# A change to a kernel

A Trainium2 kernel in raw Bass. Each change is traced through the code before it is run; then its result is given, and at the end why.

## The inputs

From the reference program:

~~~python
kernel_name = 'mk_xattn_ffn_d4_seqx_r8_9af2fc'
~~~

The reference program's inputs, by name, type and shape:

~~~text
x: float32 [16, 256, 128]
ctx_512: float32 [16, 1601, 64]
L0_xattn_Wk: float32 [128, 128]
L0_xattn_bk: float32 [128]
L0_xattn_Wq: float32 [128, 128]
L0_xattn_bq: float32 [128]
L0_xattn_Wv: float32 [128, 128]
L0_xattn_bv: float32 [128]
L0_xattn_Wck: float32 [64, 128]
L0_xattn_bck: float32 [128]
L0_xattn_Wcq: float32 [128, 128]
L0_xattn_bcq: float32 [128]
L0_xattn_Wcv: float32 [64, 128]
L0_xattn_bcv: float32 [128]
L0_xattn_Wp: float32 [128, 128]
L0_xattn_bp: float32 [128]
L0_ffn_hasher_w: float32 [32, 128]
L0_ffn_keys: float32 [32, 32]
L0_ffn_values_down: float32 [32, 128, 32]
L0_ffn_values_up: float32 [32, 32, 128]
L0_ffn_scale: float32 [1]
L1_xattn_Wq: float32 [128, 128]
L1_xattn_Wkv: float32 [256, 64]
L1_xattn_Wo: float32 [128, 128]
L1_ffn_w1: float32 [512, 128]
L1_ffn_conv_w: float32 [512, 1, 3]
L1_ffn_conv_b: float32 [512]
L1_ffn_w2: float32 [128, 512]
L2_xattn_ln1_g: float32 [128]
L2_xattn_ln1_b: float32 [128]
L2_xattn_ln2_g: float32 [128]
L2_xattn_ln2_b: float32 [128]
L2_xattn_a1_wq: float32 [16, 128, 32]
L2_xattn_a1_wk: float32 [16, 128, 32]
L2_xattn_a1_wv: float32 [16, 128, 32]
L2_xattn_a1_li1_w: float32 [512, 128]
L2_xattn_a1_li1_b: float32 [128]
L2_xattn_a1_lnx_g: float32 [128]
L2_xattn_a1_lnx_b: float32 [128]
L2_xattn_a1_lny_g: float32 [128]
L2_xattn_a1_lny_b: float32 [128]
L2_xattn_a1_ln3_g: float32 [128]
L2_xattn_a1_ln3_b: float32 [128]
L2_xattn_a1_li2_w: float32 [128, 512]
L2_xattn_a1_li2_b: float32 [512]
L2_xattn_a1_li3_w: float32 [512, 128]
L2_xattn_a1_li3_b: float32 [128]
L2_xattn_a2_wq: float32 [16, 128, 32]
L2_xattn_a2_wk: float32 [16, 64, 32]
L2_xattn_a2_wv: float32 [16, 64, 32]
L2_xattn_a2_li1_w: float32 [512, 128]
L2_xattn_a2_li1_b: float32 [128]
L2_xattn_a2_lnx_g: float32 [128]
L2_xattn_a2_lnx_b: float32 [128]
L2_xattn_a2_lny_g: float32 [64]
L2_xattn_a2_lny_b: float32 [64]
L2_xattn_a2_ln3_g: float32 [128]
L2_xattn_a2_ln3_b: float32 [128]
L2_xattn_a2_li2_w: float32 [128, 512]
L2_xattn_a2_li2_b: float32 [512]
L2_xattn_a2_li3_w: float32 [512, 128]
L2_xattn_a2_li3_b: float32 [128]
L2_ffn_Wg: float32 [8, 128]
L2_ffn_ln_scale: float32 [8, 128]
L2_ffn_ln_bias: float32 [8, 128]
L2_ffn_W1: float32 [8, 128, 32]
L2_ffn_b1: float32 [8, 32]
L2_ffn_W2: float32 [8, 32, 128]
L2_ffn_b2: float32 [8, 128]
L3_xattn_Wq: float32 [128, 128]
L3_xattn_bq: float32 [128]
L3_xattn_Wk: float32 [64, 128]
L3_xattn_bk: float32 [128]
L3_xattn_Wv: float32 [64, 128]
L3_xattn_bv: float32 [128]
L3_xattn_Wo: float32 [128, 128]
L3_xattn_bo: float32 [128]
L3_ffn_Wg: float32 [16, 128]
L3_ffn_We_gate: float32 [16, 64, 128]
L3_ffn_We_up: float32 [16, 64, 128]
L3_ffn_We_down: float32 [16, 128, 64]
L3_ffn_Ws_gate: float32 [256, 128]
L3_ffn_Ws_up: float32 [256, 128]
L3_ffn_Ws_down: float32 [128, 256]
L3_ffn_Wsg: float32 [1, 128]
~~~

## The kernel

This version passes the check below. Parts that the changes do not touch are left out, as marked.

~~~python
from contextlib import ExitStack
import concourse.bass as bass
from concourse import mybir
F32 = mybir.dt.float32
BF16 = mybir.dt.bfloat16
U32 = mybir.dt.uint32
ALU = mybir.AluOpType
ACT = mybir.ActivationFunctionType
AX = mybir.AxisListType
P = 128
BATCH, TOK, C, CC, NKEY = 16, 256, 128, 64, 1601
HEADS = 16
QUADS = HEADS // 4
QT = TOK // P
# ... lines 15 to 55 left out
class Mem:
    def __init__(self, nc, ctx, stage):
        self.nc, self.ctx, self.stage = nc, ctx, stage
    def __call__(self, name, shape, dt=F32):
        return self.ctx.enter_context(self.nc.sbuf_tensor(f"{self.stage}_{name}", shape, dt))
# ... lines 61 to 75 left out
def ln_stats(dve, S, L, tiles, rows=None):
    for t, x in enumerate(tiles):
        ins = dve.bn_stats(L.st[0:x.shape[0], t, :], x)
    L.chain(ins)
    for t, x in enumerate(tiles):
        ins = dve.bn_aggr(L.mv[0:x.shape[0], t, :], L.st[0:x.shape[0], t, :])
# ... lines 82 to 106 left out
class Source:
    def __init__(self, nk, mask, idx0, unit0, quad0):
        self.nk, self.mask = nk, mask
# ... lines 110 to 113 left out
    def unit(self, k):
        nc_ = len(self.chunks)
        return k // (4 * nc_), k // nc_ % 4, k % nc_
class Core:
    def __init__(self, G, sb, scale, bufs):
        self.S4, self.bank, self.ident = G.S4, G.bank, G.ident
        self.scale = scale
        self.probs = sb("probs", [P, bufs, 4 * TOK])
        self.unit_max = sb("unit_max", [P, QT, 4, 4])
        self.negmax = sb("negmax", [P, 2, QT, 4])
        self.negmax_row = sb("negmax_row", [4, 2, TOK], BF16)
PIECES = 4
class Ev:
# ... lines 127 to 133 stand in the diff
def plan8(sources):
    cross, own = sources[0], sources[1:]
    steps = [(s, g, t) for s in sources for g in range(QUADS) for t in range(s.T)]
    end = len(steps)
    total = BATCH * end
    at, units_at, taken = {}, {}, {}
    def put(n, place, kind, b, **k):
        e = Ev(kind, **k)
        e.batch = b
        at.setdefault((n // 2 * 2, place), []).append(e)
        return e
    def evac(n, place, e):
        done = put(n, place, "evac", e.batch)
# ... lines 147 to 150 left out
    def last(n, kind, b, **k):
# ... lines 152 to 154 left out
        taken[n] = kind
        e = put(n, "last", kind, b, **k)
        evac(n + 2, "late", e)
        return n
    for b in range(BATCH):
        base = b * end
        windows = [(cross, g, base + cross.T * (g - 1) - SPACE8, base + cross.T * g - SPACE8) for g in range(QUADS)]
        windows[0] = (cross, 0, base - SPACE8 - cross.T, base - SPACE8)
        free = base + cross.T * (QUADS - 1) - SPACE8
        for s in own:
            for g in range(QUADS):
                windows.append((s, g, free, free + s.T))
                free += s.T
# ... lines 168 to 174 stand in the diff
            put(n + 2, "late", "row", b, s=s, g=g)
    for b in range(BATCH):
        ahead, base = (b - 1) * end, b * end
        for c in range(len(cross.chunks)):
            first(ahead + 2 * c, "k_cross", b, c=c)
            put(ahead + 2 * c, "rest", "split", b, j=c)
        put(ahead, "rest", "ln_stats", b)
        put(ahead, "rest", "ln_rstd", b)
        put(ahead + 2, "rest", "ln_apply", b)
        n = last(ahead + 4, "x_turned", b)
        n = last(n + 2, "q", b)
        if own:
            n = last(n + 2, "k_own", b)
        put(n + 2, "rest", "split", b, j=len(cross.chunks))
        for part in range(3):
            put(n + 2, "rest", "write_k", b, part=part)
        for part in range(3):
            put(n + 2, "rest", "write_q", b, part=part)
        put(n + 2, "rest", "stack", b)
        for j in range((cross.T + 3) // 4):
            first(ahead + 10 + 2 * j, "v_cross", b, j=j)
        if own:
            last(ahead + 18, "v_own", b)
        done = base
        n = base
        for quad in range(QUADS * len(sources)):
            done += sources[quad // QUADS].T
            n = last(max(n + 2, done - done % 2 + 2 * (done % 2 == 0)), "quad_out", b, quad=quad)
        put(base + end, "rest", "x_res", b)
        n = last(n + 4, "heads_turned", b)
        last(n + 2, "proj", b)
    plan, gone = [], 0
    for n0 in range(-end, max(n for n, _ in at) + 2, 2):
# ... lines 208 to 225 stand in the diff
            upto = n0 + int(n0 < total and steps[n0 % end][2] == steps[n0 % end][0].T - 1)
            for i in range(gone, upto):
                s, g, t = steps[i % end]
                plan.append(Ev("pv", s=s, g=g, t=t, i=i))
                plan[-1].batch = i // end
            gone = max(gone, upto)
        plan += at.get((n0, "rest"), []) + at.get((n0, "last"), [])
    return plan
def schedule8(sources):
    cross = sources[0]
    plan = plan8(sources)
    turns, projected, n, u, q, masked, reduced = {}, {}, 0, 0, 0, 0, 0
    by_row = [0, 0]
    pv_of, taken, turned_at, masked_of, emptied = {}, {}, {}, {}, {}
    for e in plan:
        if e.kind == "pv":
# ... lines 242 to 244 left out
            e.masked = masked_of.get(e.i)
            e.emptied = emptied.get((e.batch - 1, quad))
            if e.t == e.s.T - 1:
                taken[e.batch, quad] = len(taken) + 1
        if e.kind == "unit":
            a = e.s.row_tile(e.k)
# ... lines 251 to 257 left out
        if e.kind in SIDE8:
            e.n = n
            n += 1
            if e.kind in ("k_cross", "q", "k_own"):
                projected[e.batch, e.c if e.kind == "k_cross" else len(cross.chunks)] = n
            if e.kind == "quad_out":
                e.taken = taken[e.batch, e.quad]
                emptied[e.batch, e.quad] = n
        if e.kind == "split":
            e.after = projected[e.batch, e.j]
        if e.kind == "turn":
            e.q = q
            turns[e.s, e.g, e.batch] = q
            turned_at[q] = n
            q += 1
        if e.kind == "row":
            e.q = turns[e.s, e.g, e.batch]
# ... lines 275 to 281 stand in the diff
            e.free = pv_of.get(e.i - BUFS8)
    for e in plan:
        if e.kind == "unit" and e.last:
            e.read = turned_at.get(e.q - 2)
        if e.kind == "stack":
            e.after_row = turns.get((cross, 2, e.batch - 1))
    return plan, q
class Source8(Source):
    def __init__(self, nk, mask):
        super().__init__(nk, mask, 0, 0, 0)
        self.full = nk // 512
        self.chunks = [(512 * c, min(512, nk - 512 * c)) for c in range((nk + 511) // 512)]
        self.NU = QT * 4
        self.UNITS = QT * 4 * self.full + 2
    def row_tile(self, k):
        return k % 2
    def unit8(self, k):
        if self.full and k >= QT * 4 * self.full:
            return None, None, k % 2, self.full
        j, rest = k // 2 % 2, k // 4
        return rest % QT, j, k % 2, rest // QT
def attention8(nc, G, stage, x_in, x_out, w, with_self):
    sources = [Source8(NKEY, None)] + [Source8(TOK, "causal")] * with_self
    ns = len(sources)
    cross = sources[0]
    KW = sum(s.nk for s in sources)
    k_col = [sum(s.nk for s in sources[:i]) for i in range(ns)]
    q_col = [KW + i * TOK for i in range(ns)]
    W = KW + ns * TOK
    n_quads = QUADS * ns
    n_pieces = len(cross.chunks) + 1
    tail_keys = NKEY - 512 * cross.full
    stack_dram = nc.dram_tensor(f"{stage}_stack_dram", [SLOTS, P, W], BF16, kind="Internal").ap()
    with ExitStack() as ctx:
# ... lines 316 to 319 left out
        ctxT = [sb(f"ctxT{p}", [CC, NKEY]) for p in range(2)]
# ... lines 321 to 325 left out
        stack = [sb(f"stack{p}", [P, HEADS // 2, W], BF16) for p in range(2)]
# ... lines 327 to 344 left out
        score_bank = [G.S4[:, 0, 0, :], G.S4[:, 0, 1, :], G.S4[:, 1, 0, :]]
        max_bank = [G.S4[:, 1, 1, :], G.bank[2][:, :], G.bank[3][:, :]]
        out_bank, side_bank = G.bank[0], G.bank[1]
        S = Sems(nc, ctx, stage, ["ones_in", "ahead_in", "x_res_in", "ln_done", "side_ps", "side_done", "part0", "left",
                                  "part1", "part2", "parts_out", "stacked_first", "stacked_rest", "max_in0", "max_in1", "max_scores0", "max_scores1",
                                  "max_taken", "max_rows", "scores0", "scores1", "probs", "masked", "pv", "heads_out",
# ... lines 351 to 361 left out
        with nc.Block() as block:
# ... lines 363 to 372 left out
            def _(dve):
# ... lines 374 to 383 left out
                for held in stack:
                    dve.memset(held[:, :, KW:W], 0.0)
        def rows(a, depth):
            return slice(64 * a, 64 * a + depth)
        def keys_of(s, qt, c):
            c0, n = s.chunks[c]
            return (c0, min(n, (qt + 1) * P)) if s.mask else (c0, n)
        def first_query(s, t):
            return t * P if s.mask else 0
        def rows_in(turn):
            return 16 * (turn // 2 + 1)
        def piece(j):
            return slice(*cross.chunks[j][0:1], sum(cross.chunks[j])) if j < n_pieces - 1 else slice(NKEY, W)
        def idx(e):
            return sources.index(e.s)
        def quad_of(e):
            return idx(e) * QUADS + e.g
        def is_tail(e):
            return e.s is cross and e.s.unit8(e.k)[0] is None
# ... lines 403 to 417 left out
        plan, n_turns = schedule8(sources)
        steps_in = sum(s.T for s in sources) * QUADS
        outs = SLOTS * (2 + with_self)
        def program_sync(sp):
            for held in stack:
                for a in range(2):
                    sp.dma_start(held[64 * a + 48:64 * a + 64, :, 0:KW],
                                 ones_k[:, :].rearrange("p (j n) -> p j n", j=1).to_broadcast([16, HEADS // 2, KW])
                                 ).then_inc(S["ones_in"], 16)
            for e in plan:
# ... lines 428 to 431 left out
                if e.kind == "write_k":
                    sp.wait_ge(S[f"part{e.part}"], n_pieces * (made + 1) - 1)
                    if e.part == 0 and made >= 1:
                        sp.wait_ge(S["stacked_first"], 32 * made)
                        sp.wait_ge(S["stacked_rest"], 96 * made)
                    for slot in range(SLOTS):
                        if K_PART[slot] == e.part:
                            sp.dma_start(stack_dram[slot][:, 0:NKEY], parts[:, e.part, 0:NKEY]).then_inc(S["parts_out"], 16)
                if e.kind == "write_q":
                    sp.wait_ge(S[f"part{e.part}"], n_pieces * (made + 1))
                    for slot in range(SLOTS):
                        if Q_PART[slot] == e.part:
                            sp.dma_start(stack_dram[slot][:, KW:W], parts[:, e.part, KW:W]).then_inc(S["parts_out"], 16)
                        if with_self and K_PART[slot] == e.part:
                            sp.dma_start(stack_dram[slot][:, NKEY:KW], parts[:, e.part, NKEY:KW]).then_inc(S["parts_out"], 16)
                    if e.part == 2 and ahead < BATCH:
                        sp.dma_start(ctxT[to][:, :], G.ctxT[ahead]).then_inc(S["ahead_in"], 16)
                        sp.dma_start(x_sb[to][:, :, :], x_in[ahead].rearrange("(t p) c -> p t c", p=P)).then_inc(S["ahead_in"], 16)
                if e.kind == "stack":
                    sp.wait_ge(S["parts_out"], 16 * outs * (made + 1))
                    if made >= 2:
                        sp.wait_ge(S["probs"], 2 * steps_in * (made - 1))
                    for g in range(QUADS):
                        if g == QUADS // 2 and e.after_row is not None:
                            sp.wait_ge(S[f"max_in{e.after_row % 2}"], rows_in(e.after_row))
                        for a in range(2):
                            sp.dma_start(stack[p][64 * a:64 * a + 48, 2 * g:2 * g + 2, :],
                                         stack_dram.rearrange("s (d j a) n -> a (s d) j n", j=8, a=2)[a][:, 2 * g:2 * g + 2, :]
                                         ).then_inc(S["stacked_rest" if g else "stacked_first"], 16)
                if e.kind == "proj":
                    sp.wait_ge(S["side_done"], e.n + 1)
                    sp.dma_start(x_out[e.batch].rearrange("(t p) c -> p t c", p=P), res[:, :, :]).then_inc(S["x_out"], 16)
            for k in range(2):
                sp.wait_ge(S[f"max_in{k}"], rows_in(n_turns - 1 - (n_turns - 1 - k) % 2))
# ... lines 466 to 511 stand in the diff
                    if e.s.mask:
                        pe.wait_ge(S["masked"], e.masked)
                    else:
                        pe.wait_ge(S["probs"], 2 * e.i + 2)
                    if e.t == 0 and e.taken >= 1:
                        pe.wait_ge(S["heads_out"], e.taken)
                    q0 = first_query(e.s, e.t)
                    for h in range(4):
                        o = (h % 2 * 2 + h // 2) * TOK
                        ins = pe.matmul(out_bank[32 * h:32 * h + V8, q0:TOK], v[0:n, e.t, 4 * e.g + h, :],
                                        A.probs[0:n, held, o + q0:o + TOK], start=(e.t == 0), stop=(e.t == e.s.T - 1),
                                        skip_group_check=True)
                    ins.then_inc(S["pv"], 1)
                if e.kind in SIDE8:
                    if e.n >= 1:
                        pe.wait_ge(S["side_done"], e.n)
                    if e.kind == "turn":
                        pe.wait_ge(S["max_rows"], e.q + 1)
                        for qt in range(QT):
                            ins = pe.transpose(side_bank[0:4, qt * P:(qt + 1) * P], A.negmax[:, e.q % 2, qt, :], A.ident[:, :])
                    if e.kind == "k_cross":
                        if made >= 1:
                            pe.wait_ge(S["ahead_in"], 32 * made)
                        c0, n = cross.chunks[e.c]
                        ins = pe.matmul(side_bank[:, 0:n], wk[0][:, :], ctxT[b][:, c0:c0 + n], start=True, stop=True)
                    if e.kind == "v_cross":
                        for t in range(4 * e.j, min(4 * e.j + 4, cross.T)):
                            k0, n = cross.tiles[t]
                            ins = pe.matmul(side_bank[0:n, t % 4 * P:(t % 4 + 1) * P], ctxT[b][:, k0:k0 + n], wv[0][:, :],
# ... lines 541 to 567 left out
        def program_act(act):
            for e in plan:
                p, made = e.batch % 2, e.batch
                if e.kind == "row":
                    act.wait_ge(S["side_done"], e.after)
                    c0 = q_col[idx(e)]
                    act.dma_start(stack[p][63:P:64, 2 * e.g:2 * e.g + 2, c0:c0 + TOK],
                                  A.negmax_row[0:4, e.q % 2, :]).then_inc(S[f"max_in{e.q % 2}"], 16)
                if e.kind == "exp":
                    n, b, a = e.s.tiles[e.t][1], e.i % BUFS8, e.part
                    if e.free and a == 0:
                        act.wait_ge(S["pv"], e.free)
                    q0 = first_query(e.s, e.t)
                    act.wait_ge(S[f"scores{a}"], e.i + 1)
                    act.activation(by_pair(A.probs[0:n, b, a * 512:(a + 1) * 512])[:, :, q0:TOK],
                                   by_pair(score_bank[(2 * e.i + a) % 3][0:n, :])[:, :, q0:TOK],
                                   ACT.Exp, scale=A.scale).then_inc(S["probs"], 1)
# ... lines 585 to 589 left out
                if e.kind == "evac" and e.job.kind not in ("quad_out", "proj"):
                    e = e.job
                    act.wait_ge(S["side_ps"], e.n + 1)
                    if e.kind == "turn":
# ... lines 594 to 611 left out
                    if e.kind == "q":
                        for i in range(ns):
                            ins = act.activation(qk[:, q_col[i]:q_col[i] + TOK], side_bank[:, i * TOK:(i + 1) * TOK],
                                                 ACT.Identity, bias=bq[i][:, 0:1])
                    if e.kind == "k_own":
                        ins = act.activation(qk[:, NKEY:KW], side_bank[:, 0:TOK], ACT.Identity, bias=bk[1][:, 0:1])
# ... lines 618 to 622 left out
        def program_dve(dve):
            chain = Chain(dve, S["dve_own"])
            for e in plan:
                p, made = e.batch % 2, e.batch
                if e.kind == "unit":
                    qt, j, a, c = e.s.unit8(e.k)
                    bank = max_bank[e.u % 3]
                    dve.wait_ge(S[f"max_scores{a}"], e.of_row + 1)
                    if is_tail(e):
                        ins = dve.tensor_reduce(unit_max[:, e.g % 2, :, 2 * a:2 * a + 2, c],
                                                bank[:, 0:4 * tail_keys].rearrange("p (t j n) -> p t j n", t=QT, j=2), AX.X, ALU.max)
                    elif e.s.mask == "causal":
                        n = keys_of(e.s, qt, c)[1]
                        if e.u >= 2:
                            dve.wait_ge(S["max_taken"], e.u - 1)
                        ins = dve.tensor_tensor_reduce(junk[:, e.u % 2, 0:n], bank[:, 0:n], G.past[:, qt, 0:n], 1.0, -3.0e38,
                                                       ALU.add, ALU.max, unit_max[:, e.g % 2, qt, 2 * a + j, c:c + 1])
                    else:
                        ins = dve.tensor_reduce(unit_max[:, e.g % 2, qt, 2 * a + j, c:c + 1], bank[:, 0:e.s.chunks[c][1]], AX.X, ALU.max)
                    ins.then_inc(S["max_taken"], 1)
                    if e.last:
                        dve.wait_ge(S["max_taken"], e.u + 1)
# ... lines 645 to 678 left out
                if e.kind == "evac" and e.job.kind == "proj":
                    e = e.job
                    dve.wait_ge(S["x_res_in"], 16 * (made + 1))
                    if made >= 1:
                        dve.wait_ge(S["x_out"], 16 * made)
                    for t in range(QT):
                        ins = dve.tensor_tensor(x_res[:, t, :], x_res[:, t, :], W_sb["b_out"][:, :], ALU.add)
                    chain(ins)
                    dve.wait_ge(S["side_ps"], e.n + 1)
                    ins = dve.tensor_tensor(res[:, :, :].rearrange("p t c -> p (t c)"), side_bank[:, 0:TOK],
                                            x_res[:, :, :].rearrange("p t c -> p (t c)"), ALU.add)
                    ins.then_inc(S["side_done"], 1)
            S.end_iteration(dve, "dve")
# ... lines 692 to 698 stand in the diff
                        pool.wait_ge(S["probs"], 2 * i + 2)
                        q0 = first_query(s, e.t)
                        some = A.probs[0:n, b, :].rearrange("p (h q) -> p h q", q=TOK)[:, :, q0:q0 + P]
                        pool.affine_select(out=some, in_=some, pattern=[[0, 4], [1, P]], compare_op=ALU.is_ge, fill=0.0,
                                           base=q0 - k0, channel_multiplier=-1).then_inc(S["masked"], 1)
                        pool.wait_ge(S["masked"], e.masked)
                if e.kind == "ln_rstd":
                    ln_rstd(pool, S, L, made, QT)
                    pool.wait_ge(S["ln_rstd"], made + 1)
                if e.kind == "split" and made >= 1:
                    split(pool, e)
            S.end_iteration(pool, "pool")
        with nc.Block() as block:
# ... lines 712 to 732 left out
SIDE32 = ("turn", "qk", "q", "k", "v", "ctx", "x_turned", "proj")
# ... lines 734 to 747 left out
def segment32(s, cur):
    with_tail, with_core, with_next, with_ahead = cur >= 1, 0 <= cur < BATCH, 0 <= cur + 1 < BATCH, cur + 2 < BATCH
    steps = [(g, j) for g in range(QUADS) for j in range(len(s.pairs))]
    n_steps, per_quad = len(steps), len(s.pairs)
    at, units_at = {}, {}
    def put(i, slot, kind, **k):
        at.setdefault((i, slot), []).append(Ev(kind, **k))
    def prepare(i, slot, nxt, kind, **k):
        ahead = i < 0
        if with_next if nxt or ahead else with_core:
            i += n_steps * ahead
            where, key = (units_at, i) if kind == "unit" else (at, (i, slot))
            where.setdefault(key, []).append(Ev(kind, nxt=nxt or ahead, **k))
    if s.own:
# ... lines 762 to 765 left out
        for g in range(QUADS):
            step, late = (g + 1) % QUADS, g == QUADS - 1
            prepare(step, 2, not late, "qk", g=g)
            step, late = (g + 2) % QUADS, g >= QUADS - 2
            for k in range(s.NU):
                prepare(step, 0, not late, "unit", g=g, k=k, part=max(k - 1, 0), r=int(k == s.NU - 1))
            prepare((g + 3) % QUADS, 0, g == 0, "turn", g=g)
# ... lines 773 to 775 left out
    else:
# ... lines 777 to 786 left out
        for quad in range(1, QUADS + 1):
# ... lines 788 to 791 left out
            for rel, places in PAIRS32:
                for part, first in places:
                    for k in (first, first + 1):
                        prepare(base + rel, 0, nxt, "unit", g=g, k=k, part=part, r=int(k == PAIRS32[-1][1][-1][1] + 1))
            prepare(base + 6, 1, nxt, "turn", g=g)
# ... lines 797 to 799 left out
    plan, zero = [Ev("begin")], cur * n_steps
    last = max([n_steps - 1] * with_core + [LAG32 - 1] * with_tail + [i for i, _ in at] + list(units_at))
    for i in range(last + 1):
        units, k = units_at.get(i, []), i - LAG32
        if with_core and i < n_steps:
            plan.append(Ev("scores", s=s, g=steps[i][0], j=steps[i][1], i=zero + i))
        by_part = [[e for e in units if e.part == part] for part in range(3)]
        if not s.own and by_part[0] and not any(e.kind in SIDE32 for e in at.get((i - 1, 2), []) + at.get((i, 0), [])):
            by_part[0][0].lent = True
        plan += at.get((i, 0), []) + by_part[0]
        pv = with_core and 0 <= k < n_steps - LAG32 or with_tail and -LAG32 <= k < 0
        if pv:
            plan.append(Ev("pv", s=s, g=steps[k][0], j=steps[k][1], i=zero + k))
        plan += by_part[1] + at.get((i, 1), [])
        if pv:
            plan.append(Ev("sums", s=s, g=steps[k][0], j=steps[k][1], i=zero + k))
            if steps[k][1] == per_quad - 1:
                plan.append(Ev("take", g=steps[k][0], i=zero + k))
                norm = [Ev("norm", g=steps[k][0], i=zero + k)]
# ... lines 819 to 823 left out
        if with_core and i < n_steps:
            plan.append(Ev("mix", s=s, g=steps[i][0], j=steps[i][1], i=zero + i))
        plan += at.get((i, 2), [])
    for e in plan:
        e.cur = cur
        e.batch = cur
        if e.kind in AHEAD32 and not (s.own and e.kind == "x_turned"):
# ... lines 831 to 835 left out
        elif e.kind in ("pv", "sums", "take", "norm"):
            e.batch = e.i // n_steps
    return plan
def schedule32(s):
    plan = [e for cur in range(-2, BATCH + 1) for e in segment32(s, cur)]
    n = u = casts = takes = 0
    used, uses = [0, 0, 0], [0, 0, 0]
    side, cast, rows, summed, added = {}, {}, {}, {}, {}
    for e in plan:
        if e.kind == "begin":
            e.after = side.get(("x_turned" if s.own else "ctx", 0, e.cur + 1))
        if e.kind == "ln4":
            e.after = side.get(("x_turned", 0, e.batch - 1))
        if e.kind in SIDE32:
# ... lines 850 to 853 left out
        if e.kind == "unit" or not s.own and (e.kind == "k" or e.kind == "v" and 2 * e.j + 1 < s.T):
            e.bank = 2 if e.lent else int(used[1] < used[0])
            e.given, e.jobs, e.free = used[e.bank], n, None
            uses[e.bank] += 1
            e.use = uses[e.bank]
            e.u = u
            u += 1
            used[e.bank] = u
        if e.kind in ("q", "k"):
# ... lines 863 to 866 left out
        if e.kind == "unit":
            h, qt, c = s.unit32(e.k)
# ... lines 869 to 872 left out
            if e.last:
                rows[e.g, e.batch] = len(rows) + 1
        if e.kind == "turn":
            e.rows = rows[e.g, e.batch]
        if e.kind == "scores":
            e.turn = side["turn", e.g, e.batch] if e.j == 0 else None
            e.free = summed.get(e.i - BUFS32)
        if e.kind == "mix":
            e.free = summed.get(e.i - ADDS32)
# ... lines 882 to 885 left out
        if e.kind == "sums":
            summed[e.i] = len(summed) + 1
            e.added = added.get(e.i)
# ... lines 889 to 891 left out
        if e.kind in ("take", "norm"):
            e.takes = takes
    return plan
def heads32(nc, G, stage, x_in, x1_out, x_out, w, own):
    nk, cy = (TOK, C) if own else (NKEY, CC)
    s = Source32(nk, own)
    T = s.T
    sets = 2 if own else 1
    scale = D32 ** -0.5
    tail_keys = nk - 512 * s.full
    with ExitStack() as ctx:
# ... lines 903 to 920 left out
        probs = sb("probs", [P, BUFS32, 4, 2, TOK])
# ... lines 922 to 932 left out
        score_bank = [G.S4[:, h // 2, h % 2, :] for h in range(4)]
        out_bank, side_bank, max_bank = G.bank[0], G.bank[1], G.bank[2:4] + G.bank[1:2]
        n_tiles = T + QT
        ln_piece = [range(n_tiles * j // LN_PIECES, n_tiles * (j + 1) // LN_PIECES) for j in range(LN_PIECES)]
        S = Sems(nc, ctx, stage, ["x_in", "ctx_in", "ahead_in0", "ahead_in1", "x_res_in", "x1", "x1_out", "ln_stats", "ln_done", "side_ps",
                                  "side_done", "cast", "max_scores0", "max_scores1", "max_scores2", "max_taken", "max_rows", "scores0",
                                  "scores1", "scores2", "scores3", "probs", "added", "kept", "sums", "heads_out", "normed",
# ... lines 940 to 953 left out
        def rows(h):
            return slice(D32 * h, D32 * h + D32)
# ... lines 956 to 977 left out
        plan = schedule32(s)
# ... lines 979 to 1004 left out
        def program_pe(pe):
            for e in plan:
                if e.kind == "unit":
                    h, qt, c = s.unit32(e.k)
                    bank = max_bank[e.bank]
                    if e.cast:
                        pe.wait_ge(S["side_done" if own else "cast"], e.cast)
                    if e.given:
                        pe.wait_ge(S["max_taken"], e.given)
                    if e.lent and e.jobs:
                        pe.wait_ge(S["side_done"], e.jobs)
                    q, k = q_of(qk_b, e), k_of(qk_b, e)
                    c0, n = s.chunks[c]
                    if qt is None:
                        for t in range(QT):
                            ins = pe.matmul(bank[:, t * n:(t + 1) * n], q[rows(h), t * P:(t + 1) * P], k[rows(h), c0:c0 + n],
                                            start=True, stop=True)
                    else:
                        ins = pe.matmul(bank[:, 0:n], q[rows(h), qt * P:(qt + 1) * P], k[rows(h), c0:c0 + n],
                                        start=True, stop=True)
                    ins.then_inc(S[f"max_scores{e.bank}"], 1)
                if e.kind == "scores":
                    if e.i >= 1:
                        pe.wait_ge(S["probs"], 4 * e.i)
                    if e.turn:
                        pe.wait_ge(S["side_done"], e.turn)
                    q, k, row = q_of(qk_f, e), k_of(qk_f, e), negmax_row[:, of_set(e), e.g, :]
                    for m, t, k0, n in tiles_of(e):
                        for h in range(4):
                            pe.matmul(score_bank[h][0:n, m * TOK:(m + 1) * TOK], k[rows(h), k0:k0 + n], q[rows(h), :],
                                      start=True, stop=False, skip_group_check=True)
                        for h in range(4):
                            ins = pe.matmul(score_bank[h][0:n, m * TOK:(m + 1) * TOK], ones_b[D32 * h:D32 * h + 1, 0:n],
                                            row[D32 * h:D32 * h + 1, :], start=False, stop=True, skip_group_check=True)
                            if t == s.pairs[e.j][1] - 1:
                                ins.then_inc(S[f"scores{h}"], 1)
                if e.kind == "pv":
                    b = e.i % BUFS32
                    v = v_sb[:, e.batch % 2, :, :]
                    pe.wait_ge(S["probs"], 4 * e.i + 4)
# ... lines 1045 to 1048 left out
                    for m, t, k0, n in tiles_of(e):
                        opens = e.j == 0 and m == 0
                        for h in range(4):
                            cols = slice((4 * e.g + h) * D32, (4 * e.g + h + 1) * D32)
                            out = out_bank[rows(h), :]
                            if own:
                                if m:
                                    pe.matmul(out[:, 0:P], v[0:n, t, cols], probs[0:n, b, h, m, 0:P], start=False, stop=False,
# ... lines 1057 to 1059 left out
                            else:
                                pe.matmul(out[:, 0:TOK], v[0:n, t, cols], probs[0:n, b, h, m, :], start=opens, stop=False,
                                          skip_group_check=True)
                if e.kind == "sums":
# ... lines 1064 to 1067 left out
                    for h in range(4):
                        both = added[0:n, e.i % ADDS32, h, :] if t1 - t0 == 2 else probs[0:n, e.i % BUFS32, h, 0, :]
                        ins = pe.matmul(out_bank[rows(h), TOK:2 * TOK], ones[0:n, :], both, start=False,
                                        stop=e.j == len(s.pairs) - 1, skip_group_check=True)
                    ins.then_inc(S["sums"], 1)
                if e.kind in SIDE32:
                    if e.n >= 1:
                        pe.wait_ge(S["side_done"], e.n)
                    if e.back:
                        pe.wait_ge(S["max_taken"], e.back)
                    cols = slice(e.g * P, (e.g + 1) * P)
                    m = e.batch % 2
                    if e.kind == "turn":
                        pe.wait_ge(S["max_rows"], e.rows)
# ... lines 1082 to 1088 left out
                    if e.kind == "k":
                        if e.given:
                            pe.wait_ge(S["max_taken"], e.given)
                        c0, n = k_cols(e, 0)
                        pe.matmul(side_bank[:, 0:n], W_sb["wk"][0:CC, cols], yT[m][0:CC, c0:c0 + n], start=True,
                                  stop=True).then_inc(S["side_ps"], 1)
                        c0, n = k_cols(e, 1)
                        pe.matmul(max_bank[e.bank][:, 0:n], W_sb["wk"][CC:2 * CC, cols], yT[m][CC:2 * CC, c0:c0 + n], start=True,
                                  stop=True).then_inc(S[f"max_scores{e.bank}"], 1)
                    if e.kind == "v" and own:
                        k0, n = s.tiles[e.j]
                        ins = pe.matmul(side_bank[0:n, :], yT[m][:, k0:k0 + n], W_sb["wv"][:, :], start=True, stop=True)
                    if e.kind == "v" and not own:
# ... lines 1102 to 1104 left out
                        if 2 * e.j + 1 < T:
                            if e.given:
                                pe.wait_ge(S["max_taken"], e.given)
                            pe.matmul(max_bank[e.bank][:, :], yT[m][CC:2 * CC, e.j * P:(e.j + 1) * P], W_sb["wv"][CC:2 * CC, :],
                                      start=True, stop=True).then_inc(S[f"max_scores{e.bank}"], 1)
# ... lines 1110 to 1131 left out
        def program_act(act):
            for e in plan:
                if e.kind == "scores":
# ... lines 1135 to 1138 left out
                    for h in range(4):
                        act.wait_ge(S[f"scores{h}"], e.i + 1)
                        act.activation(probs[0:n, b, h, 0:m, :].rearrange("p m q -> p (m q)"), score_bank[h][0:n, 0:m * TOK],
                                       ACT.Exp, scale=scale).then_inc(S["probs"], 1)
# ... lines 1143 to 1155 left out
                if e.kind in SIDE32 and e.kind != "proj" and not (own and e.kind == "turn"):
                    act.wait_ge(S["side_ps"], e.n + 1)
                    m = e.batch % 2
                    if e.kind == "turn":
# ... lines 1160 to 1190 left out
        def program_dve(dve):
# ... lines 1192 to 1207 left out
            for e in plan:
                b, p = e.batch, e.batch % 2
                if e.kind == "unit":
                    h, qt, c = s.unit32(e.k)
                    n, bank = s.chunks[c][1], max_bank[e.bank]
                    dve.wait_ge(S[f"max_scores{e.bank}"], e.use)
                    if qt is None:
                        ins = dve.tensor_reduce(unit_max[:, e.g % 2, :, h, c], bank[:, 0:QT * n].rearrange("p (t n) -> p t n", t=QT),
                                                AX.X, ALU.max)
                    else:
                        ins = dve.tensor_reduce(unit_max[:, e.g % 2, qt, h, c:c + 1], bank[:, 0:n], AX.X, ALU.max)
                    ins.then_inc(S["max_taken"], 1)
                    if e.last:
                        dve.wait_ge(S["max_taken"], e.u + 1)
                        dve.tensor_reduce(negmax[:, e.g % 2, :, 0:P:D32], unit_max[:, e.g % 2, :, :, 0:len(s.chunks)], AX.X,
                                          ALU.max, negate=True).then_inc(S["max_rows"], 1)
                if e.kind == "k":
                    n = k_cols(e, 1)[1]
                    dve.wait_ge(S[f"max_scores{e.bank}"], e.use)
                    dve.tensor_copy(k_tiles(e, 1), max_bank[e.bank][:, 0:n].rearrange("p (j n) -> p j n", n=P)
                                    ).then_inc(S["max_taken"], 1)
                if e.kind == "v" and not own and 2 * e.j + 1 < T:
                    dve.wait_ge(S[f"max_scores{e.bank}"], e.use)
                    dve.tensor_copy(v_sb[:, p, 2 * e.j + 1, :], max_bank[e.bank][:, :]).then_inc(S["max_taken"], 1)
                if e.kind == "turn" and own:
# ... lines 1233 to 1288 left out
        def program_pool(pool):
            for e in plan:
                if e.kind == "mix" and s.pairs[e.j][1] - s.pairs[e.j][0] == 2:
                    b = e.i % BUFS32
                    pool.wait_ge(S["probs"], 4 * e.i + 4)
                    if own:
                        for k in range(2):
                            pool.affine_select(out=kept[:, b, k, :, :], in_=probs[:, b, :, k, k * P:(k + 1) * P],
# ... lines 1297 to 1300 left out
                    pool.tensor_tensor(added[:, e.i % ADDS32, :, :], probs[:, b, :, 0, :], probs[:, b, :, 1, :],
# ... lines 1302 to 1316 left out
                if e.kind == "k":
                    c0, c1 = 1024 * e.c, min(1024 * e.c + 1024, nk)
                    pool.wait_ge(S["side_done"], e.n + 1)
                    pool.wait_ge(S["max_taken"], e.u + 1)
                    pool.tensor_copy(k_of(qk_b, e)[:, c0:c1], k_of(qk_f, e)[:, c0:c1]).then_inc(S["cast"], 1)
# ... lines 1322 to 1340 left out
class Banks:
    def __init__(self, G):
        self.all = [G.S4[:, a, c, :] for a in range(2) for c in range(2)] + [b[:, :] for b in G.bank]
def flat(t):
    return t.rearrange("p t c -> p (t c)")
def transpose_tiles(pe, bank, tiles, ident):
    for t, tile in enumerate(tiles):
        ins = pe.transpose(bank[0:tile.shape[1], t * P:(t + 1) * P], tile, ident[:, :])
    return ins
MLP_EVENTS = [(-5, "ln"), (-4, "apply"), (-3, "base"), (-2, "turn"), (-2, "turned")]
MLP_LAST = [(6, "ln_out"), (7, "apply_out")]
def mlp_plan(kh, last_ln):
    slots = {}
    for i in range(FSTEPS):
        for k in range(kh):
            slots.setdefault(i * kh + k, []).append(("hidden", i, k))
    for i in range(FSTEPS):
        for k in range(kh):
            slots.setdefault(i * kh + k + 2, []).append(("down", i, k))
        slots[i * kh + kh + 1].append(("out", i, 0))
    for i in range(FSTEPS):
        for pos, event in MLP_EVENTS + MLP_LAST * last_ln:
            slots.setdefault(i * kh + pos, []).append((event, i, 0))
    return [e for n in sorted(slots) for e in slots[n]]
def mlp32(nc, G, stage, xo_in, skip_in, add_in, out, w, last_ln):
    KH = w["li2_w"].shape[1] // P
    AHEAD = 3
    with ExitStack() as ctx:
# ... lines 1369 to 1377 left out
        S = Sems(nc, ctx, stage, [f"{n}_in{j}" for n in ("xo", "skip", "add") for j in range(AHEAD)]
                 + ["xn", "xnT_ps", "nT", "h_ps", "h", "down", "base", "total", "res", "x_out0", "x_out1", "dve_own", "pool_own",
                    "out_var", "out_eps", "out_rstd"] + LN_SEMS)
# ... lines 1381 to 1385 left out
        plan = mlp_plan(KH, last_ln)
# ... lines 1387 to 1390 left out
        with nc.Block() as block:
# ... lines 1392 to 1411 left out
            def _(pe):
                for event, i, k in plan:
                    kk = i * KH + k
                    if event == "turn":
# ... lines 1416 to 1522 left out
EXPERT_EVENTS = {
    "hash": [(-3, "ln"), (-2, "apply"), (0, "turn"), (0, "turned"), (1, "hash"), (1, "hashed"), (2, "logits"), (2, "pick"),
             (3, "exp"), (4, "gates"), (4, "parts"), (6, "gates_turn"), (6, "gates_turned")],
    "shared": [(-2, "ln"), (-1, "apply"), (0, "turn"), (0, "turned"), (1, "logits"), (1, "pick"), (2, "exp"), (3, "gates"),
               (3, "parts"), (5, "gates_turn"), (5, "gates_turned")],
    "top1": [(-2, "ln"), (-1, "apply"), (-1, "ln_again"), (0, "apply_again"), (0, "turn"), (0, "turned"), (1, "logits"),
# ... lines 1529 to 1531 left out
def expert_plan(kind, nh):
    slots = {}
    start = EXPERT_START[kind]
    for i in range(FSTEPS):
        for k in range(nh):
            slots.setdefault(i * nh + start + k, []).append(("hidden", i, k))
    for i in range(FSTEPS):
        for k in range(nh):
            n = i * nh + start + k + DOWN_AFTER
            slots.setdefault(n, []).append(("down", i, k))
            if k == nh - 1:
                slots[n].append(("out", i, 0))
    for i in range(FSTEPS):
        for pos, event in EXPERT_EVENTS[kind]:
            slots.setdefault(i * nh + pos, []).append((event, i, 0))
    return [e for n in sorted(slots) for e in slots[n]]
def experts(nc, G, stage, x_in, out, w, kind):
    K_TOP = {"hash": 4, "top1": 1, "shared": 2}[kind]
    E = {"hash": 32, "top1": 8, "shared": 16}[kind]
    EG = E + (kind == "shared")
# ... lines 1552 to 1555 left out
    with ExitStack() as ctx:
# ... lines 1557 to 1583 left out
        S = Sems(nc, ctx, stage, ["x_in0", "x_in1", "x_in2", "x_in3", "z", "xh", "xz", "zT_ps", "zT", "xhT_ps", "xhT", "hash_ps",
                                  "hash", "logits_ps", "logits", "best", "weight", "gates", "parts", "gT_ps", "gT", "up_ps",
                                  "act", "h", "down", "res", "x_out0", "x_out1", "dve_own", "pool_own"] + LN_SEMS)
# ... lines 1587 to 1612 left out
        plan = expert_plan(kind, NH)
# ... lines 1614 to 1621 left out
        with nc.Block() as block:
# ... lines 1623 to 1635 left out
            def _(pe):
                for event, i, k in plan:
# ... lines 1638 to 1664 left out
                    if event == "turn":
# ... lines 1666 to 1701 left out
            def _(act):
                for event, i, k in plan:
# ... lines 1704 to 1725 left out
                    if event == "exp":
# ... lines 1727 to 1827 left out
            def _(pool):
                chain = Chain(pool, S["pool_own"])
                for event, i, k in plan:
# ... lines 1831 to 1836 left out
                    if event == "parts":
# ... lines 1838 to 1840 left out
                        part = [gate_parts[:, :, j * EG:(j + 1) * EG] for j in range(3)]
                        chain(pool.tensor_copy(part[0], gates[:, :, :]))
                        chain(pool.tensor_tensor(rest[:, :, :], gates[:, :, :], part[0], ALU.subtract))
                        chain(pool.tensor_copy(part[1], rest[:, :, :]))
                        chain(pool.tensor_tensor(rest[:, :, :], rest[:, :, :], part[1], ALU.subtract))
                        pool.tensor_copy(part[2], rest[:, :, :]).then_inc(S["parts"], 1)
                S.end_iteration(pool, "pool")
ROUND = 1.5 * 2.0 ** 23
BIT_EVENTS = [(-6, "ln"), (-5, "apply"), (-4, "range"), (-3, "quantise"), (-2, "turn"), (-2, "turned"), (4, "steps"), (10, "out")]
def bit_plan():
    slots = {}
    for i in range(FSTEPS):
        for t in range(FT):
            slots.setdefault(i * FT + t, []).append(("conv", i, t))
    for i in range(FSTEPS):
        for t in range(FT):
            slots.setdefault(i * FT + t + 1, []).append(("top", i, t))
    for i in range(FSTEPS):
        for pos, event in BIT_EVENTS:
            slots.setdefault(i * FT + pos, []).append((event, i, 0))
        for t in range(FT):
            slots.setdefault(i * FT + 5 + t, []).append(("round", i, t))
            slots.setdefault(i * FT + 6 + t, []).append(("back", i, t))
            slots.setdefault(i * FT + 7 + t, []).append(("down", i, t))
    order = ("conv", "round", "back", "down", "turn", "turned", "top", "ln", "apply", "range", "quantise", "steps", "out")
    return [e for n in sorted(slots) for e in sorted(slots[n], key=lambda e: order.index(e[0]))]
def bit_ffn(nc, G, stage, x_in, out, w):
# ... lines 1868 to 1870 left out
    PER_B = TOK // P
    AHEAD = 5
    with ExitStack() as ctx:
# ... lines 1874 to 1878 left out
        top, unit, per = (sb(n, [P, FT, 1]) for n in ("top", "unit", "per"))
# ... lines 1880 to 1897 left out
        S = Sems(nc, ctx, stage, [f"x_in{j}" for j in range(AHEAD)]
                 + ["z", "zq", "zT_ps", "zT", "cv_ps", "s", "top", "units", "whole", "q", "qT_ps", "qT", "y_ps", "res", "x_out0",
# ... lines 1900 to 1964 left out
        plan = bit_plan()
        def wide(v):
            return v[:, :, :].to_broadcast([P, FT, C])
        with nc.Block() as block:
# ... lines 1969 to 1981 left out
            def _(pe):
                for event, i, t in plan:
                    n = i * FT + t
                    if event == "turn":
# ... lines 1986 to 1989 left out
                    if event == "conv":
# ... lines 1991 to 1994 left out
                        bank = banks[2 + n % 4]
                        pe.matmul(bank, ones_b[:, :], bias_row[:, :], start=True, stop=False)
                        for j in range(3):
                            at = t % PER_B * P + j
                            ins = pe.matmul(bank, zT[i % 2][:, t // PER_B, at:at + P], tap[j][:, :], start=False, stop=(j == 2))
# ... lines 2000 to 2044 left out
            def _(dve):
                chain = Chain(dve, S["dve_own"])
                for event, i, t in plan:
# ... lines 2048 to 2065 left out
                    if event == "range":
# ... lines 2067 to 2071 left out
                        chain(dve.reciprocal(unit[:, :, :], top[:, :, :]))
                        chain(dve.tensor_scalar(unit[:, :, :], unit[:, :, :], 127.0, None, ALU.mult))
                        chain(dve.reciprocal(per[:, :, :], unit[:, :, :]))
                    if event == "quantise":
                        m = z[i % 2][:, :, :]
                        chain(dve.tensor_tensor(m, m, wide(unit), ALU.mult))
# ... lines 2078 to 2082 left out
                    if event == "top":
                        dve.wait_ge(S["s"], n + 1)
                        if t == 0 and i >= 1:
                            dve.wait_ge(S["units"], i)
                        dve.tensor_reduce(s_top[:, t, :], s[i % 2][:, t, :], AX.X, ALU.max,
                                          apply_absolute_value=True).then_inc(S["top"], 1)
                    if event == "steps":
# ... lines 2090 to 2098 left out
                        dve.tensor_scalar(s_per[i % 2][:, :, :], s_step[:, :, :], wper[:, 1:2], None, ALU.mult).then_inc(S["units"], 1)
# ... lines 2100 to 2103 left out
                    if event == "out":
                        dve.wait_ge(S["y_ps"], (i + 1) * FT)
                        dve.wait_ge(S["units"], i + 1)
# ... lines 2107 to 2138 left out
def program(nc, d, out):
    with ExitStack() as ctx:
        G = Globals()
        G.S4 = ctx.enter_context(nc.psum_tensor("scores_ps", [P, 2, 2, 512], F32))
        G.bank = [ctx.enter_context(nc.psum_tensor(f"bank{i}", [P, 512], F32)) for i in range(4)]
# ... lines 2144 to 2153 left out
def layout(i):
# ... lines 2155 to 2183 left out
    for stage, pre in (("own_", "L2_xattn_a1_"), ("cross_", "L2_xattn_a2_")):
# ... lines 2185 to 2187 left out
        for part in range(3):
            o[32 * part:32 * part + 32] = i[pre + "li1_w"].reshape(HEADS, 32, C).transpose(1, 0, 2)
# ... lines 2190 to 2239 left out
~~~

## The check

Each version is built for the chip and then run in the instruction-level simulator with its race detector on. The run must end, and the outputs must be finite and agree with the reference within bounds. A version can fail by a data race, a semaphore race, a deadlock, NaN or inf, wrong values, a read of memory that it has not written, or a refusal by the build. The simulator fills memory that was never written with NaN and refuses most reads of bytes that still belong to an earlier tile.

## Change 1, to the kernel above

~~~diff
--- before.py
+++ after.py
@@ -127,7 +127,7 @@
     def __init__(self, kind, s=None, g=0, t=0, i=0, k=0, nxt=False, job=None, src=0, j=0, c=0, part=0, quad=0, r=0):
         self.kind, self.s, self.g, self.t, self.i, self.k, self.nxt = kind, s, g, t, i, k, nxt
         self.job, self.src, self.j, self.c, self.part, self.quad, self.r = job, src, j, c, part, quad, r
-        self.lent = False
+        self.lent = self.woven = False
 SPACE8 = 6
 BUFS8 = 4
 SIDE8 = ("turn", "k_cross", "v_cross", "x_turned", "q", "k_own", "v_own", "quad_out", "heads_turned", "proj")
@@ -168,7 +168,7 @@
         for s, g, start, stop in windows:
             n_units = cross.UNITS if s is cross else s.NU
             for k in range(n_units):
-                e = Ev("unit", s=s, g=g, k=k, r=int(k == n_units - 1))
+                e = Ev("unit", s=s, g=g, k=k ^ 1, r=int(k == n_units - 1))
                 e.batch = b
                 units_at.setdefault(start + k * (stop - start) // n_units, []).append(e)
             n = last(stop, "turn", b, s=s, g=g)
@@ -208,18 +208,20 @@
         core = 0 <= n0 < total
         for half in range(2):
             n = n0 + half
-            if core:
-                s, g, t = steps[n % end]
-                halves = [Ev("exp", s=s, g=g, t=t, i=n, part=a) for a in range(2)]
-                plan.append(Ev("scores", s=s, g=g, t=t, i=n))
-                plan[-1].batch = halves[0].batch = halves[1].batch = n // end
-            plan += units_at.get(n, [])
-            if core:
-                plan.append(halves[0])
-            if half == 0:
-                plan += at.get((n0, "late"), [])
-            if core:
-                plan.append(halves[1])
+            units = units_at.get(n, [])
+            for a in range(2):
+                mine = units[a * len(units) // 2:(a + 1) * len(units) // 2]
+                if core:
+                    s, g, t = steps[n % end]
+                    plan += [Ev("scores", s=s, g=g, t=t, i=n, part=a), Ev("exp", s=s, g=g, t=t, i=n, part=a)]
+                    plan[-2].batch = plan[-1].batch = n // end
+                    plan[-2].beside = None
+                    if mine and mine[0].s.row_tile(mine[0].k) != a:
+                        plan[-2].beside = mine[0]
+                        mine[0].woven = True
+                plan += mine
+                if half == 0 and a == 0:
+                    plan += at.get((n0, "late"), [])
             if half == 0:
                 plan += at.get((n0, "first"), [])
         if 0 <= n0 <= total:
@@ -275,7 +277,7 @@
             e.after = turned_at[e.q]
         if e.kind == "scores":
             e.turn = turns[e.s, e.g, e.batch] if e.t == 0 else None
-            if e.s.mask:
+            if e.s.mask and e.part == 1:
                 masked += 1
                 e.masked = masked_of[e.i] = masked
         if e.kind == "exp":
@@ -466,46 +468,49 @@
             sp.wait_ge(S["x_out"], 16 * BATCH)
             S.next_iteration(sp)
         def program_pe(pe):
+            def unit(e):
+                if e.u == 0:
+                    pe.wait_ge(S["ones_in"], 64)
+                if e.k == 0:
+                    pe.wait_ge(S["stacked_rest" if e.g else "stacked_first"], (96 if e.g else 32) * (e.batch + 1))
+                if e.u >= 3:
+                    pe.wait_ge(S["max_taken"], e.u - 2)
+                qt, j, a, c = e.s.unit8(e.k)
+                bank, c0 = max_bank[e.u % 3], q_col[idx(e)]
+                if is_tail(e):
+                    for t in range(QT):
+                        for j in range(2):
+                            o = (2 * t + j) * tail_keys
+                            ins = pe.matmul(bank[:, o:o + tail_keys],
+                                            stack[e.batch % 2][rows(a, 63), 2 * e.g + j, c0 + t * P:c0 + (t + 1) * P],
+                                            stack[e.batch % 2][rows(a, 63), 2 * e.g + j, NKEY - tail_keys:NKEY],
+                                            start=True, stop=True)
+                else:
+                    k0, n = keys_of(e.s, qt, c)
+                    k0 += k_col[idx(e)]
+                    ins = pe.matmul(bank[:, 0:n], stack[e.batch % 2][rows(a, 63), 2 * e.g + j, c0 + qt * P:c0 + (qt + 1) * P],
+                                    stack[e.batch % 2][rows(a, 63), 2 * e.g + j, k0:k0 + n], start=True, stop=True)
+                ins.then_inc(S[f"max_scores{a}"], 1)
             for e in plan:
                 b, made = e.batch % 2, e.batch
-                if e.kind == "unit":
-                    if e.u == 0:
-                        pe.wait_ge(S["ones_in"], 64)
-                    if e.k == 0:
-                        pe.wait_ge(S["stacked_rest" if e.g else "stacked_first"], (96 if e.g else 32) * (e.batch + 1))
-                    if e.u >= 3:
-                        pe.wait_ge(S["max_taken"], e.u - 2)
-                    qt, j, a, c = e.s.unit8(e.k)
-                    bank, c0 = max_bank[e.u % 3], q_col[idx(e)]
-                    if is_tail(e):
-                        for t in range(QT):
-                            for j in range(2):
-                                o = (2 * t + j) * tail_keys
-                                ins = pe.matmul(bank[:, o:o + tail_keys],
-                                                stack[b][rows(a, 63), 2 * e.g + j, c0 + t * P:c0 + (t + 1) * P],
-                                                stack[b][rows(a, 63), 2 * e.g + j, NKEY - tail_keys:NKEY],
-                                                start=True, stop=True)
-                    else:
-                        k0, n = keys_of(e.s, qt, c)
-                        k0 += k_col[idx(e)]
-                        ins = pe.matmul(bank[:, 0:n], stack[b][rows(a, 63), 2 * e.g + j, c0 + qt * P:c0 + (qt + 1) * P],
-                                        stack[b][rows(a, 63), 2 * e.g + j, k0:k0 + n], start=True, stop=True)
-                    ins.then_inc(S[f"max_scores{a}"], 1)
+                if e.kind == "unit" and not e.woven:
+                    unit(e)
                 if e.kind == "scores":
                     k0, n = e.s.tiles[e.t]
                     k0 += k_col[idx(e)]
-                    if e.i >= 1:
-                        pe.wait_ge(S["probs"], 2 * e.i - 1)
-                    if e.turn is not None:
+                    a = e.part
+                    if 2 * e.i + a >= 3:
+                        pe.wait_ge(S["probs"], 2 * e.i + a - 2)
+                    if e.turn is not None and a == 0:
                         pe.wait_ge(S[f"max_in{e.turn % 2}"], rows_in(e.turn))
                     q0, c0 = first_query(e.s, e.t), q_col[idx(e)]
                     for j in range(2):
-                        for a in range(2):
-                            ins = pe.matmul(score_bank[(2 * e.i + a) % 3][0:n, j * TOK + q0:(j + 1) * TOK],
-                                            stack[b][rows(a, 64), 2 * e.g + j, k0:k0 + n],
-                                            stack[b][rows(a, 64), 2 * e.g + j, c0 + q0:c0 + TOK], start=True, stop=True)
-                            if j == 1:
-                                ins.then_inc(S[f"scores{a}"], 1)
+                        ins = pe.matmul(score_bank[(2 * e.i + a) % 3][0:n, j * TOK + q0:(j + 1) * TOK],
+                                        stack[b][rows(a, 64), 2 * e.g + j, k0:k0 + n],
+                                        stack[b][rows(a, 64), 2 * e.g + j, c0 + q0:c0 + TOK], start=True, stop=True)
+                        if j == 0 and e.beside:
+                            unit(e.beside)
+                    ins.then_inc(S[f"scores{a}"], 1)
                 if e.kind == "pv":
                     n, held = e.s.tiles[e.t][1], e.i % BUFS8
                     v = v_sb[b][idx(e)]
@@ -692,7 +697,7 @@
         def program_pool(pool):
             for e in plan:
                 made = e.batch
-                if e.kind == "scores":
+                if e.kind == "scores" and e.part == 1:
                     s, b, i = e.s, e.i % BUFS8, e.i
                     k0, n = s.tiles[e.t]
                     if s.mask:
~~~

### Trace

1. The hunks, in the diff's order.
   - `Ev` gains the flag `woven`.
   - In `plan8` a unit now carries `k=k ^ 1`, while its `r` and its plan position keep the old k. This changes which half of `stack`, which query/chunk and which `max_bank` fill comes first.
   - The step loop splits `scores` into two events, `part` 0 and 1. Each is followed by its `exp` and by half of the step's units, and one unit may be tied to a `scores` event as `beside`.
   - `schedule8` counts `masked` only for part 1.
   - `program_pe` moves the unit body into `unit(e)`. It also changes the `probs` wait, the score matmul order and the place of the `scores{a}` increments.
   - `program_pool` acts only on part 1.

2. New names. `woven` is set in `__init__`, so every unit has it. `beside` is set on every `scores` event of this plan, to `None` or to a unit. `unit` takes its batch from its own `e` (`stack[e.batch % 2]`), not from the loop's `b`, so a unit of batch 1 woven beside scores of batch 0 reads the right buffer. Python's local names cause no clash.

3. The permutation `k ^ 1`. Cross has NKEY = 1601, so `full` = 3 and `UNITS` = 2·4·3 + 2 = 26. The order becomes 1, 0, 3, 2, …, 25, 24. The own source has NU = 8 and gives 1, 0, …, 7, 6. Both counts are even, so no k leaves the range. `unit8(25)` and `unit8(24)` are both tails, with a = 1 and then a = 0. `r` marks the last position, so the row is still closed by the unit issued last. The lines that set `e.u`, `e.of_row` and `e.last` are left out.

4. Waits keyed on k. The body keeps `if e.k == 0:` followed by `pe.wait_ge(S["stacked_rest" if e.g else "stacked_first"], ...)`. Before the change k = 0 was the first unit of every quad, so this wait stood ahead of all reads. Now position 0 has k = 1. Does something else hold that unit back?

5. Batch 0, quad 0, by hand. The window is `base - SPACE8 - cross.T` to `base - SPACE8`, with cross.T = 13 (1601 keys in 128-key tiles). That is steps −19 to −6. There is no `scores` event there because `core` is false for n0 < 0, so no unit is woven and PE issues them in plan order.
   - If cross comes first, the first unit has u = 0 and k = 1. It runs `pe.wait_ge(S["ones_in"], 64)`, skips the `e.k == 0` branch, and skips `max_taken` because u < 3.
   - `unit8(1)` gives qt 0, j 0, a 1, c 0. It then reads `stack[0][64:127, 0, ...]`, both the query columns and key columns 0:512.
   - Only the next unit, k = 0, waits for `stacked_first` ≥ 32.

6. Who writes those bytes? In `program_sync`, `kind == "stack"` issues `sp.dma_start(stack[p][64 * a:64 * a + 48, 2 * g:2 * g + 2, :], ...)` with `.then_inc(S["stacked_rest" if g else "stacked_first"], 16)`. For a = 1 that is partitions 64 to 111, exactly inside the unit's 64:127. `ones_in` covers only rows 48 to 63 of each half (112 to 127 here), from another DMA. It says nothing about the stack DMA.

7. Could an earlier PE wait imply it? Earlier PE jobs are `k_cross`, `x_turned`, `q`, `k_own` and `v_cross`. Their printed waits are `side_done` (evacuations) and `ahead_in`. The stack DMA lies further along: evacuation, `split`, the `part` semaphores, `write_k`/`write_q` to DRAM, `parts_out`, then `stack`. No `side_done` value follows from that chain's end. The SP queue holding the DMA in plan order does not order PE. The Trainium skill's overview says engines are independent processors joined only by semaphores, and its DMA page says the data counts as landed only at the full completion count. So the read and the DMA write are unordered.

8. Other quads and batches. For g = 1 the first unit, k = 1, reads `stack` columns 2 and 3 before `stacked_rest` ≥ 96; only `stacked_first` has been waited for. Quad 2 has quad 1's wait behind it. Quad 0 of batch 1 repeats the gap against 64: its k = 1 unit may be woven into a `scores` of batch 0, whose waits are `probs` and `max_in`. Those concern the other `stack` buffer's data, not the new DMA.

9. Score banks. Part a of step i uses bank (2i + a) % 3, last used by index 2i + a − 3. The new wait, `probs` ≥ 2i + a − 2, equals that index plus one. At i = 1, a = 1 it asks for 1, which is the exp of index 0. At i = 2, a = 0 it asks for 2. ACT issues exps in index order, so the banks are free in time. The maximum banks are S4[1,1] and banks 2 and 3, disjoint from the score banks.

10. Weaving and deadlock. The woven unit is the first after `scores` and `exp` in the plan, so PE keeps the order of u. It waits for `max_taken` ≥ u − 2, which DVE reaches from earlier units. `scores{a}` is incremented on the j = 1 matmul after the woven unit, and the needed DVE work does not depend on that exp. No cycle shows.

11. Row sums and the pool. The `max_in` wait sits at part 0 and precedes part 1 on the same PE stream. Pool at part 1 still waits for `probs` ≥ 2i + 2, and `masked` advances once a step, matching its one `affine_select`.

12. Forecast. The score pipeline holds. The certain fault is the first unit of quads 0 and 1, which reads `stack` with no wait for the DMA that fills it. The race detector should name it as an unordered read and write. A second possible label is an unwritten read or NaN, since in batch 0 PE may arrive before the DMA has written the key columns.

Verdict before the run: it fails with a data race (chance of passing: 4 in 100).

### Result

The version failed with a data race.

~~~text
RaceCondition: Single-core race (core 0)
READ(a0_stack0) without proper synchronization with prior op WRITE(a0_stack0) that updates a0_stacked_first to 32, but this READ only waited on a0_stacked_first >= 0. The prior op is SDMA packets on HWDGE queue of SP (qSPDynamicHW) engines 0,1,2,3,4,5,6,7,8,9,10,11,12,13,14,15 (#44 on engine 0).
Prior Instruction I-199 :  SP DMACopy out=[dt.bfloat16@a0_stack0_set+1212928:[[18952, 48], [2369, 2], [1, 2369]]] in=[dt.bfloat16@a0_stack_dram_set+2369:[[37904, 48], [4738, 2], [1, 2369]]] queue=qSPDynamicHW mode=Copy oob_is_err=True cce_op=AluOpType.bypass single_packet=False ant_dge_precooked=True  update:S[a0_stacked_first]+=16
Current Instruction I-884 :  PE Matmult wait:S[a0_ones_in]>=64 out=[dt.float32@scores_ps_set+1536:[[2048, 128], [1, 512]]] in=[dt.bfloat16@a0_stack0_set+1212928:[[18952, 63], [1, 512]], dt.bfloat16@a0_stack0_set+1214785:[[18952, 63], [1, 128]]] start_tensor_calc=True stop_tensor_calc=True tile_size=(64, 128) tile_position=(64, 0)  update:S[a0_max_scores1]++1
~~~

## Trying a fix

Steps 4 to 7 found it: I-884 is quad 0's opening unit, k = 1, waiting only `a0_ones_in` >= 64; SP's I-199 fills its operand at offset 1212928 and brings `a0_stacked_first` to 32. Testing for 1 restores that wait; step 8's quad 1 is cured too.

~~~diff
--- before.py
+++ after.py
@@ -472,5 +472,5 @@
                 if e.u == 0:
                     pe.wait_ge(S["ones_in"], 64)
-                if e.k == 0:
+                if e.k == 1:
                     pe.wait_ge(S["stacked_rest" if e.g else "stacked_first"], (96 if e.g else 32) * (e.batch + 1))
                 if e.u >= 3:
~~~

With counts of 26 and 8 units, `k ^ 1` always puts k = 1 first, so the wait again precedes every unit's read of its quad, and the counts stay as they were. A woven opening unit now waits between two score matmuls; its stack DMA depends on work planned earlier, so no cycle appears. The remaining risk is a second fault in the split scores, or in the left-out lines that number the units. Chance of passing: 87 in 100.

The patched version passed the check.

The pass confirms that the moved guard ends the race and that the woven opening unit's wait closes no cycle in that simulator run; the patched version was not run on a chip. The patch cures the fault: the wait precedes each quad's first read again, quad 1's included. It adds no order beyond that, and the permutation, the weaving and the split scores all stay.

## Why change 1 failed

The message shows the missing wait, and the rule that decides the case is in the Trainium skill's overview and DMA page: engines synchronize only through semaphores, and a DMA's data counts as landed at its full count. The passing kernel was safe because k = 0 led each quad, so the guard stood ahead of all its reads. A chip could read stale or unwritten keys or queries, so it could be harmed too (not run).

The trace in hindsight. The forecast was right. Steps 4 to 6 decided it. Step 8 is false in "reads `stack` columns 2 and 3": `unit8(1)` gives j = 0, so that unit reads index 2 only. Step 7 is false in its list ending "`k_own` and `v_cross`": `v_own` is asked for at `ahead + 18`, step −42 in batch 0, ahead of −19, so it belongs there. Step 1 is false in "which query/chunk": `k ^ 1` flips only the low bit, and `unit8` takes j, qt and c from `k // 2` and `k // 4`, so at each position only a, the half of `stack`, changes. The result settles step 12's choice between labels. Step 3 left `e.u`, `e.of_row` and `e.last` to left-out lines; the patched version's pass shows that they brought no fault in that run.

To carry over. When a change permutes the index of work items, check every guard that tests that index for "first" or "last", since the wait it holds moves with the old value and may no longer precede the first read.
